# A change to a kernel

A Trainium2 kernel in raw Bass. Each change is traced through the code before it is run; then its result is given, and at the end why.

## The inputs

From the reference program:

~~~python
kernel_name = 'mk_decoder_preln_d4_seqx_r8_3357f6'
~~~

The reference program's inputs, by name, type and shape:

~~~text
x: float32 [8, 128, 128]
ctx_1024: float32 [8, 128, 128]
mask_BxSxS2_bf0: bool [8, 128, 128]
L0_attn_Wq: float32 [128, 1024]
L0_attn_Wkv: float32 [128, 64]
L0_attn_null_kv: float32 [64]
L0_attn_Wout: float32 [1024, 128]
L0_xattn_Wk: float32 [128, 128]
L0_xattn_bk: float32 [128]
L0_xattn_Wq: float32 [128, 128]
L0_xattn_bq: float32 [128]
L0_xattn_Wv: float32 [128, 128]
L0_xattn_bv: float32 [128]
L0_xattn_W1: float32 [128, 512]
L0_xattn_b1: float32 [512]
L0_xattn_W2: float32 [512, 128]
L0_xattn_b2: float32 [128]
L0_ffn_w_gate: float32 [512, 128]
L0_ffn_w_up: float32 [512, 128]
L0_ffn_w_down: float32 [128, 512]
L1_attn_in_proj_w: float32 [644, 128]
L1_attn_conv_w: float32 [384, 4]
L1_attn_conv_b: float32 [384]
L1_attn_init_states: float32 [4, 64, 64]
L1_attn_dt_bias: float32 [4]
L1_attn_A_log: float32 [4]
L1_attn_D: float32 [4]
L1_attn_norm_w: float32 [256]
L1_attn_out_proj_w: float32 [128, 256]
L1_xattn_wq_w: float32 [128, 128]
L1_xattn_wq_b: float32 [128]
L1_xattn_wk_w: float32 [128, 128]
L1_xattn_wk_b: float32 [128]
L1_xattn_wv_w: float32 [128, 128]
L1_xattn_wv_b: float32 [128]
L1_xattn_wo_w: float32 [128, 128]
L1_xattn_wo_b: float32 [128]
L1_ffn_router_scale: float32 [128]
L1_ffn_router_w: float32 [128, 8]
L1_ffn_gating_w: float32 [8, 2, 256, 128]
L1_ffn_linear_w: float32 [8, 256, 128]
L1_ffn_per_expert_scale: float32 [8]
L2_attn_Wq: float32 [128, 768]
L2_attn_Wk: float32 [128, 768]
L2_attn_Wv: float32 [128, 1536]
L2_attn_Wg: float32 [128, 1536]
L2_attn_Wo: float32 [1536, 128]
L2_attn_conv_q: float32 [768, 4]
L2_attn_conv_k: float32 [768, 4]
L2_attn_conv_v: float32 [1536, 4]
L2_attn_Wgk: float32 [128, 12]
L2_attn_Wb: float32 [128, 12]
L2_attn_b_b: float32 [12]
L2_attn_A_log: float32 [12]
L2_attn_dt_bias: float32 [12]
L2_attn_g_norm_weight: float32 [128]
L2_xattn_w_q: float32 [128, 128]
L2_xattn_b_q: float32 [128]
L2_xattn_w_k: float32 [128, 128]
L2_xattn_b_k: float32 [128]
L2_xattn_w_v: float32 [128, 128]
L2_xattn_b_v: float32 [128]
L2_xattn_w_o: float32 [128, 128]
L2_xattn_b_o: float32 [128]
L2_ffn_router_w: float32 [64, 128]
L2_ffn_correction_bias: float32 [64]
L2_ffn_up_w: float32 [64, 128, 64]
L2_ffn_down_w: float32 [64, 64, 128]
L2_ffn_shared_up_w: float32 [128, 256]
L2_ffn_shared_down_w: float32 [256, 128]
L3_attn_w_r: float32 [128, 128]
L3_attn_w_k: float32 [128, 128]
L3_attn_w_v: float32 [128, 128]
L3_attn_w_g: float32 [128, 128]
L3_attn_w_o: float32 [128, 128]
L3_attn_time_maa_k: float32 [128]
L3_attn_time_maa_v: float32 [128]
L3_attn_time_maa_r: float32 [128]
L3_attn_time_maa_g: float32 [128]
L3_attn_time_decay: float32 [16]
L3_attn_time_faaaa: float32 [16]
L3_attn_ln_g: float32 [128]
L3_attn_ln_b: float32 [128]
L3_xattn_Wq: float32 [128, 128]
L3_xattn_Wk: float32 [128, 128]
L3_xattn_Wv: float32 [128, 128]
L3_xattn_Wo: float32 [128, 128]
L3_ffn_W1: float32 [8, 128, 512]
L3_ffn_b1: float32 [8, 512]
L3_ffn_W2: float32 [8, 512, 128]
L3_ffn_b2: float32 [8, 128]
L3_ffn_Wr: float32 [128, 8]
L3_ffn_br: float32 [8]
~~~

## The kernel

This version passes the check below. Parts that the changes do not touch are left out, as marked.

~~~python
import numpy as np
import concourse.bass as bass
from concourse import mybir
F32 = mybir.dt.float32
BF16 = mybir.dt.bfloat16
U8 = mybir.dt.uint8
ALU = mybir.AluOpType
ACT = mybir.ActivationFunctionType
X = mybir.AxisListType.X
B, T, D = 8, 128, 128
H, HD = 16, 8
TOK = B * T
# ... lines 13 to 48 left out
class Pack:
    def __init__(self, tile, places, loaded):
        self.tile, self.places, self.loaded = tile, places, loaded
# ... lines 52 to 63 left out
def layer_norm(nc, g, st, loads, awaited):
    norm = Norm(nc, g, st)
    with nc.Block() as block:
        @block.sync
        def _(sp):
            start_loads(sp, loads, awaited)
        @block.vector
        def _(dve):
            for half in range(2):
                norm.center(dve, half)
            for half in range(2):
                norm.variance(dve, half)
            for half in range(2):
                norm.scale(dve, half)
        @block.gpsimd
        def _(pool):
            norm.set_power(pool)
            for half in range(2):
                norm.invert(pool, half)
        @block.tensor
        def _(pe):
            for half in range(2):
                norm.turn(pe, half, g.bank[half])
        @block.scalar
        def _(act):
            for half in range(2):
                norm.square(act, half)
            for half in range(2):
                norm.keep(act, half, g.bank[half])
def start_loads(sp, loads, awaited):
    for pack, source in loads:
        sp.dma_start(pack.tile, source).then_inc(pack.loaded, 16)
    for pack in awaited:
        sp.wait_ge(pack.loaded, 16)
def turn_context(nc, g, loads):
    with Stage(nc, "context") as st:
        ctx = st.sb("ctx", [T, B, D])
        loaded, turned = st.sem("loaded"), st.sem("turned")
        with nc.Block() as block:
            @block.sync
            def _(sp):
                sp.dma_start(g.const.tile, g.dram["const"]).then_inc(g.const.loaded, 16)
                sp.dma_start(g.x[:], g.dram["x"].rearrange("b t d -> t b d")).then_inc(g.x_loaded, 16)
                sp.dma_start(ctx[:], g.dram["ctx_1024"].rearrange("b t d -> t b d")).then_inc(loaded, 16)
                for pack, source in loads:
                    sp.dma_start(pack.tile, source).then_inc(pack.loaded, 16)
                sp.dma_start(g.mask8[:], g.dram["mask"].rearrange("b q k -> q b k")).then_inc(g.mask_loaded, 16)
            @block.tensor
            def _(pe):
                pe.wait_ge(g.const.loaded, 16)
                pe.wait_ge(loaded, 16)
                for half in range(2):
                    for j in range(4):
                        last = nc.tensor.transpose(g.bank[half][:, j * T:(j + 1) * T], ctx[:, 4 * half + j, :], g.ident)
                    last.then_inc(turned, 1)
            @block.scalar
            def _(act):
                for half in range(2):
                    act.wait_ge(turned, half + 1)
                    nc.scalar.activation(g.ctxT[:, half * HALF:(half + 1) * HALF], g.bank[half][:], ACT.Copy)
            @block.vector
            def _(dve):
                dve.wait_ge(g.const.loaded, 16)
                dve.wait_ge(g.x_loaded, 16)
                nc.vector.tensor_copy(g.ident_bf[:], g.ident)
                nc.vector.tensor_copy(g.causal_bf[:, 0, :], g.const["neg_causal"])
                nc.vector.tensor_copy(g.shifted_bf[:, 0, :], g.const["neg_shifted"])
                nc.vector.tensor_reduce(g.in_group[:], g.const["head"].rearrange("p (i r) -> p r i", r=4), X, ALU.add)
            @block.gpsimd
            def _(pool):
                nc.gpsimd.memset(g.ones_slots[:], 0.0)
                pool.drain()
                for s in range(4):
                    nc.gpsimd.memset(g.ones_slots[:, s, s * HD:(s + 1) * HD], 1.0)
def multi_query_attention(nc, g, w, st):
    NH, DH, Q = 16, 64, 4
# ... lines 140 to 153 left out
        st.sem(s) for s in ("proj", "kept_even", "kept_odd", "kv_made", "null_made", "null_kept"))
# ... lines 155 to 157 left out
        st.sem(s) for s in names)
    bank = g.bank
    with nc.Block() as block:
        @block.gpsimd
        def _(pool):
            nc.gpsimd.memset(kv[:, :, DH:DH + 1], 1.0)
        @block.tensor
        def _(pe):
            pe.wait_ge(w.loaded, 16)
# ... lines 167 to 187 left out
        def _(act):
            for m in range(0, 2 * (NH // 2 + 1), 2):
                act.wait_ge(proj, m + 1)
                dst = qT[:, m // 2, :] if m // 2 < NH // 2 else kvT[:]
                nc.scalar.activation(dst[:, 0:HALF], bank[m % 6][:], ACT.Copy).then_inc(kept_even, 1)
        @block.vector
        def _(dve):
            for m in range(1, 2 * (NH // 2 + 1), 2):
                dve.wait_ge(proj, m + 1)
                dst = qT[:, m // 2, :] if m // 2 < NH // 2 else kvT[:]
                nc.vector.tensor_copy(dst[:, HALF:TOK], bank[m % 6][:]).then_inc(kept_odd, 1)
            dve.wait_ge(kv_made, 1)
            nc.vector.tensor_copy(kv[:, :, 0:DH], rows_of(bank[6][:], B))
            dve.wait_ge(null_made, 1)
            nc.vector.tensor_copy(null_q[:], bank[7][:, 0:NH]).then_inc(null_kept, 1)
            dve.wait_ge(null_made, 2)
            nc.vector.tensor_copy(null_score[:], rows_of(bank[7][:, 0:B * NH], B))
# ... lines 205 to 208 left out
    with nc.Block() as block:
        @block.gpsimd
        def _(pool):
            def stage(n, u):
# ... lines 213 to 216 left out
            def step(i, r):
                if has_unit(i, r, -2, PER) and (r + 2) % UN == 0:
                    m, n, u, q, e = unit_of(i, r + 2)
                    stage(n, u)
# ... lines 221 to 227 left out
            stage(0, 0)
# ... lines 229 to 280 left out
        def _(act):
            def stage(n, u):
# ... lines 283 to 285 left out
            def step(i, r):
                if has_unit(i, r, -2, PER) and (r + 2) % UN == 0:
                    m, n, u, q, e = unit_of(i, r + 2)
                    stage(n, u)
# ... lines 290 to 294 left out
                if has_unit(i, r, 0, PER):
                    m, n, u, q, e = unit_of(i, r)
                    act.wait_ge(centered, done(m))
                    nc.scalar.activation(p[:, e, :], p[:, e, :], ACT.Exp, scale=SCALE).then_inc(exped, 1)
# ... lines 299 to 304 left out
            stage(0, 0)
# ... lines 306 to 341 left out
class Norm:
    def __init__(self, nc, g, st):
        self.nc, self.g = nc, g
        (self.centered, self.squared, self.var_ready, self.rstd_ready, self.h_ready, self.turned, self.hT_kept,
         self.power_set) = (st.sem("norm_" + s) for s in ("centered", "squared", "var_ready", "rstd_ready", "h_ready",
                                                          "turned", "hT_kept", "power_set"))
        self.total, self.mean, self.sq, self.sumsq, self.var, self.rstd, self.power = g.norm_scratch
    def center(self, dve, half):
        nc, g, b = self.nc, self.g, slice(4 * half, 4 * half + 4)
        nc.vector.tensor_reduce(self.total[:, b], g.x[:, b, :], X, ALU.add)
        dve.drain()
        nc.vector.tensor_scalar(self.mean[:, b], self.total[:, b], 1.0 / D, None, ALU.mult)
        dve.drain()
        nc.vector.tensor_tensor(g.h[:, b, :], g.x[:, b, :], bc(self.mean[:, b], 2, D),
                                ALU.subtract).then_inc(self.centered, 1)
    def square(self, act, half):
        b = slice(4 * half, 4 * half + 4)
        act.wait_ge(self.centered, half + 1)
        self.nc.scalar.activation(self.sq[:, b, :], self.g.h[:, b, :], ACT.Square).then_inc(self.squared, 1)
    def variance(self, dve, half, eps=1e-5):
        nc, b = self.nc, slice(4 * half, 4 * half + 4)
        dve.wait_ge(self.squared, half + 1)
        nc.vector.tensor_reduce(self.sumsq[:, b], self.sq[:, b, :], X, ALU.add)
        dve.drain()
        nc.vector.tensor_scalar(self.var[:, b], self.sumsq[:, b], 1.0 / D, eps, ALU.mult, ALU.add).then_inc(self.var_ready, 1)
    def set_power(self, pool):
        self.nc.gpsimd.memset(self.power[:], -0.5).then_inc(self.power_set, 1)
    def invert(self, pool, half):
        b = slice(4 * half, 4 * half + 4)
        pool.wait_ge(self.power_set, 1)
        pool.wait_ge(self.var_ready, half + 1)
        self.nc.gpsimd.tensor_tensor(self.rstd[:, b], self.var[:, b], self.power[:, b], ALU.pow).then_inc(self.rstd_ready, 1)
    def scale(self, dve, half):
        nc, g, b = self.nc, self.g, slice(4 * half, 4 * half + 4)
        dve.wait_ge(self.rstd_ready, half + 1)
        nc.vector.tensor_tensor(g.h[:, b, :], g.h[:, b, :], bc(self.rstd[:, b], 2, D), ALU.mult).then_inc(self.h_ready, 1)
    def turn(self, pe, half, bank):
        pe.wait_ge(self.h_ready, half + 1)
        for j in range(4):
            last = self.nc.tensor.transpose(bank[:, j * T:(j + 1) * T], self.g.h[:, 4 * half + j, :], self.g.ident)
        last.then_inc(self.turned, 1)
    def keep(self, act, half, bank):
        act.wait_ge(self.turned, half + 1)
        self.nc.scalar.activation(self.g.hT[:, half * HALF:(half + 1) * HALF], bank[:], ACT.Copy).then_inc(self.hT_kept, 1)
def small_head_attention(nc, g, w, st, scale, keys_from, mask=None, mask_source=None, out_weight=None):
    PAIRS = 2 * B
    norm = Norm(nc, g, st)
# ... lines 389 to 397 left out
        st.sem(s) for s in ("cleared", "shift_ready", "mask_ready", "q_made", "q_kept", "k_made", "k_kept", "k_kept_too",
                            "kT_kept", "v_made", "v_kept", "biased", "scored", "centered", "exped", "turned", "pT_kept",
                            "mixed", "raw_kept", "sums_turned", "inverted", "widened", "spread", "normed", "projected",
                            "added"))
    bank = g.bank
# ... lines 403 to 411 left out
    with nc.Block() as block:
        @block.sync
        def _(sp):
            start_loads(sp, st.loads, [])
        @block.gpsimd
        def _(pool):
            norm.set_power(pool)
# ... lines 419 to 421 left out
            pool.wait_ge(w.loaded, 16)
# ... lines 423 to 426 left out
            norm.invert(pool, 0)
            norm.invert(pool, 1)
# ... lines 429 to 442 left out
        def _(pe):
# ... lines 444 to 452 left out
            def make_queries(half):
                pe.wait_ge(norm.hT_kept, half + 1)
# ... lines 455 to 477 left out
            def turn(P):
# ... lines 479 to 514 left out
            pe.wait_ge(w.loaded, 16)
# ... lines 516 to 518 left out
            norm.turn(pe, 0, hT_bank[0])
# ... lines 520 to 524 left out
            norm.turn(pe, 1, hT_bank[1])
# ... lines 526 to 528 left out
            for P in range(PAIRS + 4):
# ... lines 530 to 538 left out
                if P < PAIRS:
                    turn(P)
# ... lines 541 to 543 left out
        def _(act):
            def keep_keys():
                act.wait_ge(shift_ready, 1)
                act.wait_ge(k_made, 1)
                for r in range(4):
                    nc.scalar.activation(ks[:, r, 0:HALF], k_bank[0][:], ACT.Identity, bias=shift[:, r:r + 1],
                                         scale=g.in_group[:, r:r + 1]).then_inc(k_kept, 1)
# ... lines 551 to 558 left out
            def weigh(P):
                for m in (2 * P, 2 * P + 1):
                    act.wait_ge(centered, m + 1)
                    nc.scalar.activation(p[:, m % 4, :], p[:, m % 4, :], ACT.Exp, scale=scale).then_inc(exped, 1)
            def keep(P):
                n = P // 2
                if P % 2 == 0 and n >= 2:
                    act.wait_ge(mixed, n - 1)
                for e in range(2):
                    act.wait_ge(turned, 2 * P + e + 1)
                    nc.scalar.activation(pT[:, n % 2, 2 * (P % 2) + e, :], tps[e][:], ACT.Copy).then_inc(pT_kept, 1)
# ... lines 570 to 574 left out
            norm.square(act, 0)
            norm.square(act, 1)
            if not keys_here:
                keep_keys()
            norm.keep(act, 0, hT_bank[0])
# ... lines 580 to 583 left out
            norm.keep(act, 1, hT_bank[1])
# ... lines 585 to 587 left out
            for P in range(PAIRS + 1):
                if P < PAIRS:
                    weigh(P)
# ... lines 591 to 594 left out
                if P < PAIRS:
                    keep(P)
        @block.vector
        def _(dve):
            def center(P):
# ... lines 600 to 609 left out
            def invert(n):
                dve.wait_ge(sums_turned, n + 1)
                if n >= 2:
                    dve.wait_ge(widened, n - 1)
                nc.vector.reciprocal(inv[:, n % 2, :], rows_of(mix_part(n, TURNED), H)[:, :, 0]).then_inc(inverted, 1)
# ... lines 615 to 623 left out
            norm.center(dve, 0)
            norm.center(dve, 1)
            norm.variance(dve, 0)
            norm.variance(dve, 1)
            norm.scale(dve, 0)
            norm.scale(dve, 1)
            for P in range(PAIRS + 4):
                n = P // 2
                if P < PAIRS:
                    center(P)
                if P % 2 == 1 and n - 2 >= 0 and out_weight is not None:
                    add(n - 2)
                if P % 2 == 1 and 1 <= n <= B:
                    invert(n - 1)
# ... lines 638 to 640 left out
def cross_attention(nc, g, w, st):
    small_head_attention(nc, g, w, st, HD ** -0.5, g.ctxT, out_weight=w["wo"])
def masked_cross_attention(nc, g, w, st):
    mask = st.sb("mask", [T, B, T], BF16)
    small_head_attention(nc, g, w, st, HD ** -0.5, g.ctxT, lambda n: mask[:, n, :], (mask, g.mask8), out_weight=w["wo"])
def attention_with_mlp(nc, g, w, st):
    NJ = 4
    bank = g.bank
# ... lines 649 to 669 left out
        def _(act):
            for m in range(2 * NJ):
                j, half = m % NJ, m // NJ
                act.wait_ge(up, m + 1)
                nc.scalar.activation(hid[:, j, half * HALF:(half + 1) * HALF], bank[m % 6][:], ACT.Gelu,
                                     bias=w["b1"][:, j:j + 1]).then_inc(kept, 1)
        @block.vector
        def _(dve):
            nc.vector.tensor_tensor(g.x[:], g.x[:], bc(w["b2"], 1, B), ALU.add)
            dve.drain()
            for half in range(2):
                b = slice(4 * half, 4 * half + 4)
                dve.wait_ge(down, half + 1)
                nc.vector.tensor_tensor(g.x[:, b, :], g.x[:, b, :], rows_of(bank[6 + half][:], 4), ALU.add)
class SoftmaxRouter:
    E = 8
    def __init__(self, nc, g, w, st):
        self.nc, self.g, self.w = nc, g, w
        E = self.E
        self.combine = st.sb("combine", [T, B, E])
        self.logit, self.best, self.keep = st.sb("logit", [T, B, E]), st.sb("best", [T, B, 8]), st.sb("keep", [T, B, E])
        self.total, self.combT = st.sb("total", [T, B]), st.sb("combT", [E, TOK])
# ... lines 692 to 695 left out
    def tensor(self, pe):
        nc, g, w = self.nc, self.g, self.w
        for b in range(B):
            last = nc.tensor.matmul(g.bank[7][:, b * self.E:(b + 1) * self.E], g.hT[:, b * T:(b + 1) * T], w["router"],
                                    start=True, stop=True)
        last.then_inc(self.made, 1)
    def turn_weights(self, pe):
        nc, g = self.nc, self.g
        pe.wait_ge(self.routed, 1)
        for b in range(B):
            last = nc.tensor.transpose(g.bank[6 + b // 4][0:self.E, (b % 4) * T:(b % 4 + 1) * T], self.combine[:, b, :],
# ... lines 707 to 715 left out
    def scalar(self, act):
        act.wait_ge(self.centered, 1)
        self.nc.scalar.activation(self.logit[:], self.logit[:], ACT.Exp).then_inc(self.exped, 1)
    def keep_weights(self, act):
        act.wait_ge(self.combine_turned, 1)
        for half in range(2):
            last = self.nc.scalar.activation(self.combT[:, half * HALF:(half + 1) * HALF],
                                             self.g.bank[6 + half][0:self.E, :], ACT.Copy)
        last.then_inc(self.combT_kept, 1)
    def vector(self, dve):
        nc, g, w, E = self.nc, self.g, self.w, self.E
        logit, best, keep, total = self.logit, self.best, self.keep, self.total
        dve.wait_ge(self.made, 1)
        nc.vector.tensor_tensor(logit[:], rows_of(g.bank[7][:, 0:B * E], B), bc(w["br"], 1, B), ALU.add)
        dve.drain()
        for b in range(B):
            nc.vector.max(best[:, b, :], logit[:, b, :])
        dve.drain()
        nc.vector.tensor_tensor(keep[:], logit[:], best[:, :, 1:2].to_broadcast([T, B, E]), ALU.is_ge)
        dve.drain()
        nc.vector.tensor_tensor(logit[:], logit[:], best[:, :, 0:1].to_broadcast([T, B, E]),
                                ALU.subtract).then_inc(self.centered, 1)
        dve.wait_ge(self.exped, 1)
        nc.vector.tensor_tensor(keep[:], keep[:], logit[:], ALU.mult)
        dve.drain()
        nc.vector.tensor_reduce(total[:], keep[:], X, ALU.add)
        dve.drain()
        nc.vector.reciprocal(total[:], total[:])
        dve.drain()
        nc.vector.tensor_tensor(self.combine[:], keep[:], bc(total[:], 2, E), ALU.mult).then_inc(self.routed, 1)
# ... lines 746 to 750 left out
class RenormedRouter:
    E = 8
    def __init__(self, nc, g, w, st):
        self.nc, self.g, self.w = nc, g, w
        E = self.E
        self.combine = st.sb("combine", [T, B, E])
        self.sq, self.meansq, self.rms = st.sb("sq", [T, B, D]), st.sb("meansq", [T, B]), st.sb("rms", [T, B])
        self.power, self.router = st.sb("power", [T, B]), st.sb("router", [D, E])
        self.logit, self.best, self.keep = st.sb("logit", [T, B, E]), st.sb("best", [T, B, 8]), st.sb("keep", [T, B, E])
        self.total, self.fix = st.sb("total", [T, B]), st.sb("fix", [T, B])
        self.power_set, self.squared, self.rms_ready, self.router_ready, self.made, self.centered, self.exped = (
            st.sem(s) for s in ("power_set", "squared", "rms_ready", "router_ready", "made", "centered", "exped"))
    def gpsimd(self, pool):
        nc = self.nc
        nc.gpsimd.memset(self.power[:], -0.5).then_inc(self.power_set, 1)
        pool.wait_ge(self.power_set, 1)
        pool.wait_ge(self.squared, 1)
        nc.gpsimd.tensor_tensor(self.rms[:], self.meansq[:], self.power[:], ALU.pow).then_inc(self.rms_ready, 1)
    def tensor(self, pe):
        nc, g = self.nc, self.g
        pe.wait_ge(self.router_ready, 1)
        for b in range(B):
            last = nc.tensor.matmul(g.bank[7][:, b * self.E:(b + 1) * self.E], g.hT[:, b * T:(b + 1) * T], self.router[:],
                                    start=True, stop=True)
        last.then_inc(self.made, 1)
# ... lines 776 to 784 stand in the diff
        nc.vector.tensor_tensor(self.sq[:], g.h[:], g.h[:], ALU.mult)
        dve.drain()
# ... lines 787 to 792 stand in the diff
        dve.drain()
        for b in range(B):
            nc.vector.max(best[:, b, :], logit[:, b, :])
        dve.drain()
        nc.vector.tensor_tensor(keep[:], logit[:], best[:, :, 1:2].to_broadcast([T, B, E]), ALU.is_ge)
        dve.drain()
        nc.vector.tensor_tensor(logit[:], logit[:], best[:, :, 0:1].to_broadcast([T, B, E]),
                                ALU.subtract).then_inc(self.centered, 1)
        dve.wait_ge(self.exped, 1)
        nc.vector.tensor_tensor(keep[:], keep[:], logit[:], ALU.mult)
        dve.drain()
        nc.vector.tensor_reduce(total[:], keep[:], X, ALU.add)
        dve.drain()
        nc.vector.tensor_scalar(fix[:], total[:], 0.0, None, ALU.is_le)
        dve.drain()
        nc.vector.tensor_tensor(total[:], total[:], fix[:], ALU.add)
        dve.drain()
        nc.vector.reciprocal(total[:], total[:])
        dve.drain()
        nc.vector.tensor_tensor(keep[:], keep[:], bc(total[:], 2, E), ALU.mult)
        dve.drain()
        nc.vector.tensor_tensor(self.combine[:], keep[:], bc(w["expert_scale"], 1, B), ALU.mult)
def route_grouped_top8(nc, g, w, st, combine):
    E, G = 64, 8
    bank = g.bank
    score, biased, chosen = st.sb("score", [T, B, E]), st.sb("biased", [T, B, E]), st.sb("chosen", [T, B, E])
    rest = st.sb("rest", [T, B, E])
    top1, top2, count = st.sb("top1", [T, B * G]), st.sb("top2", [T, B * G]), st.sb("count", [T, B * G])
    gsum, gbest, gkeep = st.sb("gsum", [T, B, G]), st.sb("gbest", [T, B, 8]), st.sb("gkeep", [T, B * G])
    best, total = st.sb("best", [T, B, 8]), st.sb("total", [T, B])
    made, sigmoid_ready = st.sem("made"), st.sem("sigmoid_ready")
    groups = lambda t: t[:].rearrange("p b (g e) -> p (b g) e", e=G)
    with nc.Block() as block:
        @block.tensor
        def _(pe):
            pe.wait_ge(w.loaded, 16)
            for b in range(B):
                last = nc.tensor.matmul(bank[0][:, b * E:(b + 1) * E], g.hT[:, b * T:(b + 1) * T], w["router"],
                                        start=True, stop=True)
            last.then_inc(made, 1)
        @block.scalar
        def _(act):
            act.wait_ge(made, 1)
            nc.scalar.activation(score[:], rows_of(bank[0][:], B), ACT.Sigmoid).then_inc(sigmoid_ready, 1)
        @block.vector
        def _(dve):
# ... lines 839 to 864 left out
            for b in range(B):
                nc.vector.max(best[:, b, :], biased[:, b, :])
            dve.drain()
            for b in range(B):
                nc.vector.match_replace(rest[:, b, :], best[:, b, :], biased[:, b, :], NEG)
# ... lines 870 to 874 left out
            nc.vector.tensor_reduce(total[:], chosen[:], X, ALU.add)
            dve.drain()
            nc.vector.tensor_scalar(total[:], total[:], 1e-20, None, ALU.add)
            dve.drain()
            nc.vector.reciprocal(total[:], total[:])
            dve.drain()
            nc.vector.tensor_scalar(total[:], total[:], 2.5, None, ALU.mult)
            dve.drain()
            nc.vector.tensor_tensor(combine[:, :, 0:E], chosen[:], bc(total[:], 2, E), ALU.mult)
def squared_experts(nc, g, w, st, combine, widths):
    UN = len(widths)
    bank = g.bank
# ... lines 887 to 890 left out
        st.sem(s) for s in ("staged", "hidden", "part", "weighed", "scaled", "turned", "aT_kept", "summed", "added"))
# ... lines 892 to 981 left out
            credit(dve, scaled, added)
            pipeline(dve, step, PER, LAG)
def many_experts(nc, g, w, st):
    combine = st.sb("combine", [T, B, 68])
    with nc.Block() as block:
        @block.gpsimd
        def _(pool):
            nc.gpsimd.memset(combine[:, :, 64:68], 1.0)
    route_grouped_top8(nc, g, w, st, combine)
# ... lines 991 to 997 stand in the diff
    up, out = bank[0:4], bank[4:6]
    UNITS = 2 * E
# ... lines 1000 to 1007 stand in the diff
            def project_up(m):
                half, ex, u = unit(m)
                for j in range(2 * TILES):
                    if m >= 1:
                        freed = activated if j < TILES else gated
                        pe.wait_ge(freed, TILES * (m - 1) + j % TILES + 1)
                    at = (2 * TILES * ex + j) * 128
                    nc.tensor.matmul(up[j][:], w["up"][:, at:at + 128], g.hT[:, half * HALF:(half + 1) * HALF],
                                     start=True, stop=True).then_inc(hidden, 1)
            def project_down(m):
                half, ex, u = unit(m)
                pe.wait_ge(gated, TILES * (m + 1))
                if m >= 2:
                    pe.wait_ge(added, m - 1)
                for b in range(4):
                    for j in range(TILES):
                        at = (TILES * ex + j) * D
# ... lines 1025 to 1041 stand in the diff
                        act.wait_ge(gated, TILES * (m - 2) + j + 1)
                    nc.scalar.activation(act_out[:, u, j, :], up[j][:], ACT.Gelu_apprx_tanh).then_inc(activated, 1)
        @block.vector
        def _(dve):
            def gate(m):
                half, ex, u = unit(m)
                if m >= 2:
                    dve.wait_ge(summed, m - 1)
                for j in range(TILES):
                    dve.wait_ge(activated, TILES * m + j + 1)
                    dve.wait_ge(hidden, 2 * TILES * m + TILES + j + 1)
                    nc.vector.tensor_tensor(aT[:, u, j, :], up[TILES + j][:], act_out[:, u, j, :],
                                            ALU.mult).then_inc(gated, 1)
            def weigh(m):
                half, ex, u = unit(m)
                dve.wait_ge(summed, m + 1)
                dve.drain()
                for b in range(4):
                    seq = 4 * half + b
                    last = nc.vector.scalar_tensor_tensor(g.x[:, seq, :], out[u][:, b * D:(b + 1) * D],
# ... lines 1062 to 1076 stand in the diff
    rows_loaded, rows_turned, shift_kept, hidden, activated, summed, added = (
        st.sem(s) for s in ("rows_loaded", "rows_turned", "shift_kept", "hidden", "activated", "summed", "added"))
    up, out = bank[0:4], bank[4:6]
    UNITS, LATE = 2 * E, 3
    bias_at = w.places["b1"][0]
# ... lines 1082 to 1087 stand in the diff
                "o (a b) -> (o a) b", a=E * TILES)).then_inc(rows_loaded, 16)
        @block.tensor
        def _(pe):
            def project_up(m):
                half, ex, u = unit(m)
                for j in range(TILES):
                    if m >= 1:
                        pe.wait_ge(activated, TILES * (m - 1) + j + 1)
                    at = (TILES * ex + j) * 128
                    nc.tensor.matmul(up[j][:], w["up"][:, at:at + 128], g.hT[:, half * HALF:(half + 1) * HALF],
                                     start=True, stop=True).then_inc(hidden, 1)
            def project_down(m):
                half, ex, u = unit(m)
                pe.wait_ge(activated, TILES * (m + 1))
                if m >= 2:
                    pe.wait_ge(added, m - 1)
                for b in range(4):
                    for j in range(TILES):
                        at = (TILES * ex + j) * D
                        last = nc.tensor.matmul(out[u][:, b * D:(b + 1) * D], aT[:, u, j, b * T:(b + 1) * T],
# ... lines 1108 to 1117 stand in the diff
                if m == LATE:
                    route.turn_weights(pe)
                project_down(m)
                if m == LATE:
# ... lines 1122 to 1133 stand in the diff
                    act.wait_ge(hidden, TILES * m + j + 1)
                    nc.scalar.activation(aT[:, u, j, :], up[j][:], ACT.Gelu,
                                         bias=shift[:, TILES * ex + j:TILES * ex + j + 1]).then_inc(activated, 1)
                if m == LATE + 1:
                    route.keep_weights(act)
        @block.vector
        def _(dve):
            def weigh(m):
                half, ex, u = unit(m)
                dve.wait_ge(summed, m + 1)
                dve.drain()
                for b in range(4):
                    seq = 4 * half + b
                    last = nc.vector.scalar_tensor_tensor(g.x[:, seq, :], out[u][:, b * D:(b + 1) * D],
# ... lines 1148 to 1153 stand in the diff
                if m == LATE:
                    dve.drain()
                    route.add_biases(dve)
def ternary_ffn(nc, g, w, st):
    INNER = 512
    bank = g.bank
    mats = ("gate", "up", "down")
    rowsum = st.sb("rowsum", [128, 3])
    unit, unit_inv = st.sb("unit", [128, 3]), st.sb("unit_inv", [128, 3])
# ... lines 1163 to 1167 left out
        st.sem(s) for s in ("summed", "means", "quantised", "turned", "hqT_kept"))
    with nc.Block() as block:
        @block.tensor
        def _(pe):
            pe.wait_ge(summed, 1)
            nc.tensor.matmul(bank[2][:, 0:3], g.const["ones"], rowsum[:], start=True, stop=True).then_inc(means, 1)
            for half in range(2):
                pe.wait_ge(quantised, 1)
                for j in range(4):
                    last = nc.tensor.transpose(g.bank_bf[half][:, j * T:(j + 1) * T], hq[:, 4 * half + j, :],
                                               g.ident_bf[:])
                last.then_inc(turned, 1)
        @block.scalar
        def _(act):
            for half in range(2):
                act.wait_ge(turned, half + 1)
                nc.scalar.activation(hqT[:, half * HALF:(half + 1) * HALF], g.bank_bf[half][:, 0:HALF], ACT.Copy)
        @block.vector
        def _(dve):
            dve.wait_ge(w.loaded, 16)
# ... lines 1188 to 1221 left out
        st.sem(s) for s in ("hidden", "silu_ready", "rounded", "prod_turned", "prodT_kept", "made", "added"))
    gate, up, tps, out = bank[0:2], bank[2:4], g.bank_bf[4:6], bank[6:8]
# ... lines 1224 to 1226 left out
    with nc.Block() as block:
        @block.tensor
        def _(pe):
            def step(i, r):
                if has_unit(i, r, 0, PER):
                    n, u = sequence(i, r)
                    pe.wait_ge(rounded, done(n - 2))
                    for at, j in ((gate[u], 0), (up[u], 1)):
# ... lines 1235 to 1255 left out
        def _(act):
            def step(i, r):
                if has_unit(i, r, 0, PER):
# ... lines 1259 to 1261 left out
                    nc.scalar.activation(gated[:, u, :], gate[u][:], ACT.Silu,
                                         scale=gate_scale[:, bass.ds(n, 1)]).then_inc(silu_ready, 1)
# ... lines 1264 to 1299 left out
def time_mix(nc, g, w, st):
    bank = g.bank
# ... lines 1302 to 1305 left out
    v, gate = st.sb("v", [T, B, D]), st.sb("gate", [T, B, D])
# ... lines 1307 to 1309 left out
        st.sem(s) for s in ("bonus_ready", "projT", "proj", "blended", "rates", "powers", "powers_ready"))
    hT3 = rows_of(g.hT[:], B)
    vh = rows_of(g.region_a[:, 0:2 * H * (D + HD)], 2)
    with nc.Block() as block:
        @block.gpsimd
        def _(pool):
            pool.wait_ge(w.loaded, 16)
            nc.gpsimd.tensor_tensor(bonus[:], bc(g.ident, 1, H), bc(w["bonus"], 2, T), ALU.mult).then_inc(bonus_ready, 1)
            nc.gpsimd.memset(vh[:], 0.0)
        @block.vector
        def _(dve):
            dve.wait_ge(w.loaded, 16)
# ... lines 1322 to 1355 left out
        def _(act):
            act.wait_ge(w.loaded, 16)
            nc.scalar.activation(rate[:], w["decay"], ACT.Exp).then_inc(rates, 1)
            act.wait_ge(powers, 1)
            nc.scalar.activation(weight[:], weight[:], ACT.Exp, scale=-1.0).then_inc(powers_ready, 1)
# ... lines 1361 to 1363 left out
            for half in range(2):
                act.wait_ge(proj, 3 + half)
                nc.scalar.activation(gate[:, 4 * half:4 * half + 4, :], rows_of(bank[6 + half][:], 4), ACT.Silu)
# ... lines 1367 to 1372 left out
        st.sem(x) for x in ("oT_kept", "o_made", "staged", "staged_too", "scored", "decayed", "summed", "var_ready", "rstd_ready", "y_ready", "y_turned",
                            "yT_kept", "made", "added"))
# ... lines 1375 to 1380 left out
    with nc.Block() as block:
        @block.gpsimd
        def _(pool):
            def stage(n, u):
                nc.gpsimd.tensor_tensor(rs[:, u, 0:H // 2, :], bc(rT[:, bass.ds(n * T, T)], 1, H // 2),
                                        bc(g.const["head"][:, 0:H // 2], 2, T), ALU.mult).then_inc(staged, 1)
            def step(i, r):
                if has_unit(i, r, -3, PER) and (r + 3) % UN == 0:
                    m, n, u, q, e = unit_of(i, r + 3)
                    pool.wait_ge(scored, done(UN * (n - 2) + UN - 1))
                    stage(n, u)
# ... lines 1392 to 1397 left out
            stage(0, 0)
# ... lines 1399 to 1437 left out
        def _(act):
            def stage(n, u):
# ... lines 1440 to 1442 left out
                for h in range(H // 2, H):
                    last = nc.scalar.activation(rs[:, u, h, :], rT[:, bass.ds(n * T, T)], ACT.Copy,
                                                scale=g.const["head"][:, h:h + 1])
                last.then_inc(staged_too, 1)
            def step(i, r):
# ... lines 1448 to 1451 left out
                if has_unit(i, r, -2, PER) and (r + 2) % UN == 0:
                    m, n, u, q, e = unit_of(i, r + 2)
                    act.wait_ge(summed, done(UN * (n - 2) + UN - 1))
                    stage(n, u)
# ... lines 1456 to 1461 left out
            stage(0, 0)
            pipeline(act, step, PER, LAG)
        @block.vector
        def _(dve):
# ... lines 1466 to 1481 left out
            def norm_outputs(n, u):
# ... lines 1483 to 1490 left out
                nc.vector.tensor_tensor(y[:, u, :], y[:, u, :], gate[:, n, :], ALU.mult).then_inc(y_ready, 1)
# ... lines 1492 to 1510 left out
def softplus_tail(nc, dve, e, u, log_u, fix):
    nc.vector.tensor_scalar(u, u, -1.0, None, ALU.add)
    dve.drain()
    nc.vector.tensor_scalar(fix, u, 0.0, None, ALU.is_equal)
    dve.drain()
    nc.vector.tensor_tensor(u, u, fix, ALU.add)
    nc.vector.tensor_tensor(log_u, log_u, fix, ALU.add)
# ... lines 1518 to 1522 left out
def state_space(nc, g, w, st):
    NH, DH, DS, TAPS = 4, 64, 64, 4
    DI = NH * DH
    bank = g.bank
# ... lines 1527 to 1529 left out
    dt, e, u1, log_u, fix = (st.sb(x, [T, B, NH]) for x in ("dt", "e", "u1", "log_u", "fix"))
# ... lines 1531 to 1533 left out
        st.sem(x) for x in ("proj", "raw_kept", "convolved", "z_made", "z_kept", "dt_made", "pads_set", "abs_ready",
                            "e_ready", "u_ready", "log_ready", "rate_ready"))
    with nc.Block() as block:
        @block.gpsimd
        def _(pool):
            nc.gpsimd.memset(raw[:, :, :, 0:TAPS - 1], 0.0).then_inc(pads_set, 1)
        @block.tensor
        def _(pe):
            pe.wait_ge(w.loaded, 16)
# ... lines 1543 to 1562 left out
        def _(act):
            act.wait_ge(w.loaded, 16)
            nc.scalar.activation(rate[:], w["a_log"], ACT.Exp).then_inc(rate_ready, 1)
            act.wait_ge(abs_ready, 1)
            nc.scalar.activation(e[:], e[:], ACT.Exp, scale=-1.0).then_inc(e_ready, 1)
# ... lines 1568 to 1583 left out
        def _(dve):
            dve.wait_ge(w.loaded, 16)
# ... lines 1586 to 1594 left out
            softplus_tail(nc, dve, e[:], u1[:], log_u[:], fix[:])
# ... lines 1596 to 1618 left out
    sq, meansq, rstd, power = st.sb("sq", [T, DI]), st.sb("meansq", [T, 2]), st.sb("rstd", [T, 2]), st.sb("power", [T, 1])
    yT = st.sb("yT", [128, 2, 2, T])
    staged, exponents, prods, decay_ready, pairs, summed, y_made, rms_ready, y_ready, y_turned, yT_kept, made, added = (
        st.sem(x) for x in ("staged", "exponents", "prods", "decay_ready", "pairs", "summed", "y_made", "rms_ready", "y_ready",
                            "y_turned", "yT_kept", "made", "added"))
# ... lines 1624 to 1629 left out
    with nc.Block() as block:
        @block.gpsimd
        def _(pool):
            def step(i, r):
# ... lines 1634 to 1640 left out
                if has_unit(i, r, 2, PER):
                    n, u = sequence(i, r - 2)
                    pool.wait_ge(y_made, done(n))
                    nc.gpsimd.tensor_tensor(rstd[:, u:u + 1], meansq[:, u:u + 1], power[:], ALU.pow).then_inc(rms_ready, 1)
# ... lines 1645 to 1706 left out
        def _(dve):
            def step(i, r):
# ... lines 1709 to 1730 left out
                if has_unit(i, r, 1, PER):
# ... lines 1732 to 1741 left out
                    nc.vector.tensor_reduce(meansq[:, u:u + 1], sq[:], X, ALU.add)
                    dve.drain()
                    nc.vector.tensor_scalar(meansq[:, u:u + 1], meansq[:, u:u + 1], 1.0 / DI, 1e-5, ALU.mult,
# ... lines 1745 to 1747 left out
def delta_rule(nc, g, w, st):
    NH, DK, DV, TAPS, G, NB = 12, 64, 128, 4, 4, 32
# ... lines 1750 to 1753 left out
    bank, banks = g.bank, g.banks
# ... lines 1755 to 1757 left out
    rate, beta, e, u1, log_u, fix = (st.sb(x, [T, B, NH]) for x in ("rate", "beta", "e", "u1", "log_u", "fix"))
# ... lines 1759 to 1765 left out
    gate = from_spare(B * G * DV).rearrange("p (b d) -> p b d", b=B)
# ... lines 1767 to 1840 left out
    with nc.Block() as block:
# ... lines 1842 to 1919 left out
        def _(pe):
# ... lines 1921 to 2086 left out
            pe.wait_ge(w.loaded, 16)
# ... lines 2088 to 2131 left out
        def _(act):
            def scale_taps(M):
# ... lines 2134 to 2141 left out
                if M in pool_tiles:
# ... lines 2143 to 2146 left out
                    for i in range(3):
                        nc.scalar.activation(tap_scratch(M, i), projected(M), ACT.Copy, scale=taps[:, i:i + 1])
                nc.scalar.activation(tile_of(M), projected(M), ACT.Copy, scale=taps[:, 3:4]).then_inc(tapped, 1)
# ... lines 2150 to 2157 left out
            def keep_gate(k):
# ... lines 2159 to 2161 left out
                nc.scalar.activation(gate[:, n, :], bank_gate[n % 2], ACT.Silu).then_inc(gate_kept, 1)
# ... lines 2163 to 2175 left out
            def scale_values(k):
# ... lines 2177 to 2181 left out
                for h in range(G):
                    last = nc.scalar.activation(R[:, n, h, :], bank_values[u][:, h * DV:(h + 1) * DV], ACT.Copy,
                                                scale=unscale[:, n, h:h + 1])
# ... lines 2185 to 2215 left out
            def square(k):
                act.wait_ge(o_made, k + 1)
                after(act, var_ready, k)
                nc.scalar.activation(osq, flat(bank_out[k % 2]), ACT.Square).then_inc(squares_ready, 1)
# ... lines 2220 to 2223 left out
            act.wait_ge(w.loaded, 16)
# ... lines 2225 to 2229 left out
            nc.scalar.activation(e[:], e[:], ACT.Exp, scale=-1.0).then_inc(e_ready, 1)
            nc.scalar.activation(beta[:], beta[:], ACT.Exp, scale=-1.0).then_inc(beta_kept, 1)
# ... lines 2232 to 2247 left out
            for hg in range(GROUPS):
# ... lines 2249 to 2269 left out
                for s in range(B + 2):
# ... lines 2271 to 2281 left out
                    if 1 <= s <= B:
                        square(k - 1)
# ... lines 2284 to 2288 left out
        def _(dve):
# ... lines 2290 to 2400 left out
            def gate_outputs(k):
# ... lines 2402 to 2404 left out
                for h in range(G):
                    last = nc.vector.scalar_tensor_tensor(y[:, h, :], bank_out[u][:, h * DV:(h + 1) * DV], rstd[:, u, h:h + 1],
                                                          gate[:, n, h * DV:(h + 1) * DV], ALU.mult, ALU.mult)
# ... lines 2408 to 2421 left out
            def finish_rates():
                dve.wait_ge(log_ready, 1)
                softplus_tail(nc, dve, e[:], u1[:], log_u[:], fix[:])
# ... lines 2425 to 2428 left out
            dve.wait_ge(w.loaded, 16)
# ... lines 2430 to 2474 left out
                    if more and s <= B and s % 2 == 1:
                        tap(M, 2)
                    if more and s < B and s % 2 == 0:
                        tap(M + 1 if s else first + B + 4, 0)
                    if more and s == 6:
                        keep_norms(hg + 1)
STAGES = [
    ("L0_attn", multi_query_attention), ("L0_xattn", attention_with_mlp), ("L0_ffn", ternary_ffn),
    ("L1_attn", state_space), ("L1_xattn", cross_attention), ("L1_ffn", gated_experts),
# ... lines 2484 to 2489 stand in the diff
    g.banks = nc.alloc_psum_tensor("banks", [128, 8, HALF], F32)
    g.bank = [g.banks[:, n, :] for n in range(8)]
    g.bank_bf = [t[:].bitcast(BF16) for t in g.bank]
    sb = nc.alloc_sbuf_tensor
    g.x, g.h = sb("x", [T, B, D], F32), sb("h", [T, B, D], F32)
    g.hT, g.ctxT = sb("hT", [D, TOK], F32), sb("ctxT", [D, TOK], F32)
    g.ident_bf = sb("ident_bf", [T, T], BF16)
    g.causal_bf, g.shifted_bf = sb("causal_bf", [T, 1, T], BF16), sb("shifted_bf", [T, 1, T], BF16)
    g.in_group, g.ones_slots = sb("in_group", [128, 4], F32), sb("ones_slots", [T, 4, 32], F32)
    g.mask8 = sb("mask8", [T, B, T], U8)
    g.mask_loaded = nc.alloc_semaphore("mask_loaded")
    g.norm_scratch = [sb(f"norm_{n}", [T, B] + [D] * (n == "squares"), F32)
                      for n in ("total", "mean", "squares", "sumsq", "var", "rstd", "power")]
# ... lines 2503 to 2531 left out
    late = {"L1_attn": ["L2_attn"], "L2_xattn": ["L2_ffn", "L3_attn", "L3_xattn", "L3_ffn"]}
    late = {at: [n for n in names if n in packs] if at in packs else [] for at, names in late.items()}
    g.ident = g.const["ident"]
    early = [name for name, _ in run if not any(name in names for names in late.values())]
    early.insert(3, "tables")
    packs["tables"] = g.tables
    turn_context(nc, g, [(packs[n], dram[n]) for n in early])
    tables_from = next((name for name, _ in run if name in [n for n, _ in STAGES[3:]]), None)
    for name, stage in run:
# ... lines 2541 to 2547 stand in the diff
        @block.sync
        def _(sp):
            sp.dma_start(out.rearrange("b t d -> t b d"), g.x[:]).then_inc(stored, 16)
            sp.wait_ge(stored, 16)
def constants():
    r, c = np.arange(128)[:, None], np.arange(128)[None, :]
    f = np.float32
    return [
        ("ident", np.eye(128, dtype=f)),
# ... lines 2557 to 2612 left out
def pieces_of(i):
# ... lines 2614 to 2617 left out
    return {
# ... lines 2619 to 2634 left out
        "L0_ffn": [("gate", i["L0_ffn_w_gate"].T), ("up", i["L0_ffn_w_up"].T),
# ... lines 2636 to 2677 left out
~~~

## The check

Each version is built for the chip and then run in the instruction-level simulator with its race detector on. The run must end, and the outputs must be finite and agree with the reference within bounds. A version can fail by a data race, a semaphore race, a deadlock, NaN or inf, wrong values, a read of memory that it has not written, or a refusal by the build. The simulator fills memory that was never written with NaN and refuses most reads of bytes that still belong to an earlier tile. The race detector takes semaphore waits and drains, with what follows from them, as order. Queue order serves between TensorE's matmuls and transposes, except in the row-tile case below; on another engine it does not order a compute instruction's write after an earlier compute instruction's read, whatever the distance. It also counts as data races, when nothing orders them, two engines on one PSUM bank and 32-partition quadrant, reads included; two matmuls from different row tiles of one tiling mode into one bank and quadrant; and two Pool instructions in which different Q7 cores both read or both write the same 16 partitions, the cores being counted from each operand's start partition. A wait on an engine's compute instruction covers its earlier compute instructions. Most reads of SBUF or PSUM bytes last written under another tensor's name are refused, padding included.

## Change 1, to the kernel above

~~~diff
--- before.py
+++ after.py
@@ -776,9 +776,8 @@
     def scalar(self, act):
         act.wait_ge(self.centered, 1)
         self.nc.scalar.activation(self.logit[:], self.logit[:], ACT.Exp).then_inc(self.exped, 1)
-    def vector(self, dve):
-        nc, g, w, E = self.nc, self.g, self.w, self.E
-        logit, best, keep, total, fix, meansq = self.logit, self.best, self.keep, self.total, self.fix, self.meansq
+    def square_rows(self, dve):
+        nc, g, w, meansq = self.nc, self.g, self.w, self.meansq
         dve.wait_ge(w.loaded, 16)
         nc.vector.tensor_scalar(self.router[:], w["router"], w["router_scale"], float(D) ** -0.5,
                                 ALU.mult, ALU.mult).then_inc(self.router_ready, 1)
@@ -787,6 +786,9 @@
         nc.vector.tensor_reduce(meansq[:], self.sq[:], X, ALU.add)
         dve.drain()
         nc.vector.tensor_scalar(meansq[:], meansq[:], 1.0 / D, 1e-6, ALU.mult, ALU.add).then_inc(self.squared, 1)
+    def vector(self, dve):
+        nc, g, w, E = self.nc, self.g, self.w, self.E
+        logit, best, keep, total, fix = self.logit, self.best, self.keep, self.total, self.fix
         dve.wait_ge(self.rms_ready, 1)
         dve.wait_ge(self.made, 1)
         nc.vector.tensor_tensor(logit[:], rows_of(g.bank[7][:, 0:B * E], B), bc(self.rms[:], 2, E), ALU.mult)
@@ -991,7 +993,7 @@
     squared_experts(nc, g, w, st, combine, [HALF] * 8 + [256])
 def gated_experts(nc, g, w, st):
     E, TILES = 8, 2
-    route = RenormedRouter(nc, g, w, st)
+    norm, route = Norm(nc, g, st), RenormedRouter(nc, g, w, st)
     bank = g.bank
     act_out, aT = st.sb("act_out", [128, 2, TILES, HALF]), st.sb("aT", [128, 2, TILES, HALF])
     hidden, activated, gated, summed, added = (st.sem(s) for s in ("hidden", "activated", "gated", "summed", "added"))
@@ -1000,8 +1002,14 @@
     def unit(m):
         return m // E, m % E, m % 2
     with nc.Block() as block:
+        @block.sync
+        def _(sp):
+            start_loads(sp, st.loads, [])
         @block.gpsimd
         def _(pool):
+            norm.set_power(pool)
+            norm.invert(pool, 0)
+            norm.invert(pool, 1)
             route.gpsimd(pool)
         @block.tensor
         def _(pe):
@@ -1025,17 +1033,28 @@
                         last = nc.tensor.matmul(out[u][:, b * D:(b + 1) * D], aT[:, u, j, b * T:(b + 1) * T],
                                                 w["down"][:, at:at + D], start=(j == 0), stop=(j == TILES - 1))
                 last.then_inc(summed, 1)
+            pe.wait_ge(w.loaded, 16)
+            norm.turn(pe, 0, bank[6])
+            pe.wait_ge(norm.hT_kept, 1)
+            project_up(0)
+            norm.turn(pe, 1, out[0])
+            pe.wait_ge(norm.hT_kept, 2)
             route.tensor(pe)
-            project_up(0)
             for m in range(UNITS):
                 if m + 1 < UNITS:
                     project_up(m + 1)
                 project_down(m)
         @block.scalar
         def _(act):
-            route.scalar(act)
+            norm.square(act, 0)
+            norm.square(act, 1)
+            norm.keep(act, 0, bank[6])
             for m in range(UNITS):
                 half, ex, u = unit(m)
+                if m == 1:
+                    norm.keep(act, 1, out[0])
+                if m == 2:
+                    route.scalar(act)
                 for j in range(TILES):
                     act.wait_ge(hidden, 2 * TILES * m + j + 1)
                     if m >= 2:
@@ -1062,15 +1081,22 @@
                                                           route.combine[:, seq, ex:ex + 1], g.x[:, seq, :],
                                                           ALU.mult, ALU.add)
                 last.then_inc(added, 1)
+            norm.center(dve, 0)
+            norm.center(dve, 1)
+            norm.variance(dve, 0)
+            norm.variance(dve, 1)
+            norm.scale(dve, 0)
+            norm.scale(dve, 1)
+            route.square_rows(dve)
+            gate(0)
             route.vector(dve)
-            for m in range(UNITS):
+            for m in range(1, UNITS):
                 gate(m)
-                if m >= 1:
-                    weigh(m - 1)
+                weigh(m - 1)
             weigh(UNITS - 1)
 def wide_experts(nc, g, w, st):
     E, TILES = 8, 4
-    route = SoftmaxRouter(nc, g, w, st)
+    norm, route = Norm(nc, g, st), SoftmaxRouter(nc, g, w, st)
     bank = g.bank
     rows, shift = st.sb("rows", [E * TILES, 128]), st.sb("shift", [128, E * TILES])
     aT = st.sb("aT", [128, 2, TILES, HALF])
@@ -1082,6 +1108,11 @@
     def unit(m):
         return m // E, m % E, m % 2
     with nc.Block() as block:
+        @block.gpsimd
+        def _(pool):
+            norm.set_power(pool)
+            norm.invert(pool, 0)
+            norm.invert(pool, 1)
         @block.sync
         def _(sp):
             sp.dma_start(rows[:], g.dram["L3_ffn"][0:1, bias_at:bias_at + E * TILES * 128].rearrange(
@@ -1108,10 +1139,14 @@
                                                 w["down"][:, at:at + D], start=(j == 0), stop=(j == TILES - 1))
                 last.then_inc(summed, 1)
             pe.wait_ge(w.loaded, 16)
-            route.tensor(pe)
-            project_up(0)
             pe.wait_ge(rows_loaded, 16)
             nc.tensor.transpose(bank[6][:, 0:E * TILES], rows[:], g.ident[0:E * TILES, 0:E * TILES]).then_inc(rows_turned, 1)
+            norm.turn(pe, 0, out[0])
+            pe.wait_ge(norm.hT_kept, 1)
+            project_up(0)
+            norm.turn(pe, 1, out[1])
+            pe.wait_ge(norm.hT_kept, 2)
+            route.tensor(pe)
             for m in range(UNITS):
                 if m + 1 < UNITS:
                     project_up(m + 1)
@@ -1122,12 +1157,17 @@
                     route.weigh_biases(pe)
         @block.scalar
         def _(act):
-            route.scalar(act)
             act.wait_ge(rows_turned, 1)
             nc.scalar.activation(shift[:], bank[6][:, 0:E * TILES], ACT.Copy).then_inc(shift_kept, 1)
             act.wait_ge(shift_kept, 1)
+            norm.square(act, 0)
+            norm.square(act, 1)
+            norm.keep(act, 0, out[0])
+            norm.keep(act, 1, out[1])
             for m in range(UNITS):
                 half, ex, u = unit(m)
+                if m == 1:
+                    route.scalar(act)
                 if m >= 2:
                     act.wait_ge(summed, m - 1)
                 for j in range(TILES):
@@ -1148,6 +1188,12 @@
                                                           route.combine[:, seq, ex:ex + 1], g.x[:, seq, :],
                                                           ALU.mult, ALU.add)
                 last.then_inc(added, 1)
+            norm.center(dve, 0)
+            norm.center(dve, 1)
+            norm.variance(dve, 0)
+            norm.variance(dve, 1)
+            norm.scale(dve, 0)
+            norm.scale(dve, 1)
             route.vector(dve)
             for m in range(UNITS):
                 weigh(m)
@@ -2484,6 +2530,7 @@
     ("L2_attn", delta_rule), ("L2_xattn", cross_attention), ("L2_ffn", many_experts),
     ("L3_attn", time_mix), ("L3_xattn", masked_cross_attention), ("L3_ffn", wide_experts),
 ]
+NORM_INSIDE = [cross_attention, masked_cross_attention, attention_with_mlp, gated_experts, wide_experts]
 def build(nc, dram, out, layouts, first=0, last=12):
     g = Net()
     g.dram = dram
@@ -2541,7 +2588,7 @@
         with Stage(nc, name) as st:
             st.loads = [(packs[n], dram[n]) for n in late.get(name, [])]
             awaited = [g.tables] if name == tables_from else []
-            if stage not in (cross_attention, masked_cross_attention, attention_with_mlp):
+            if stage not in NORM_INSIDE:
                 layer_norm(nc, g, st, st.loads, awaited)
             stage(nc, g, packs[name], st)
     with nc.Block() as block:
~~~

### Trace

1. The hunks in order.
- `RenormedRouter.vector` is split: `square_rows` (router, sq, meansq; `router_ready`, `squared`) and `vector` (the rest).
- `gated_experts` gains `Norm`, a sync block `start_loads(sp, st.loads, [])`, and Pool norm calls.
- Gated PE: `norm.turn` into `bank[6]` and `out[0]` (bank 4), waits on `hT_kept`, `project_up(0)` moved before `route.tensor`.
- Gated ACT: squares, keeps from `bank[6]` and `out[0]`, `route.scalar` at m == 2.
- Gated DVE: norm calls, `square_rows`, `gate(0)`, `route.vector`, loop from m = 1.
- `wide_experts` gains `Norm` and a Pool block; PE turns into `out[0]`, `out[1]` (banks 4, 5); the `rows` transpose comes first; ACT runs `route.scalar` at m == 1; DVE gains norm calls.
- `NORM_INSIDE` drops the separate `layer_norm` block for both stages.

2. What leaves with `layer_norm`? Its sync part did `start_loads(sp, loads, awaited)`. `late` has keys `L1_attn` and `L2_xattn` only, so `st.loads` is empty for `L1_ffn` and `L3_ffn`. `tables_from` is the first run name in `STAGES[3:]`, `L1_attn` with first = 0, so `awaited` is empty too. The block boundary between norm and experts also goes; everything it ordered now needs a semaphore, taken below. `Stage.sem` is left out; `small_head_attention` shows `Norm` built inside a stage, and it is now built once per stage, not twice.

3. Gated, can the queues lock? Norm chain: center gives `centered` 1, 2; ACT squares give `squared` 1, 2; variance gives `var_ready`; Pool inverts give `rstd_ready`; scale gives `h_ready` 1, 2. No step needs PE. PE turns half 0 (`turned` 1), ACT keeps (`hT_kept` 1), `project_up(0)` gives `hidden` 1 to 4 with no waits. Turn 1 gives `turned` 2. ACT m = 0 waits `hidden` 1, 2, gives `activated` 1, 2, then at m = 1 keeps half 1 (`hT_kept` 2). `route.tensor` waits `router_ready`, from `square_rows`, which needs only `w.loaded`; `made` = 1. DVE `gate(0)` waits `activated` 1, 2 and `hidden` 3, 4: `gated` = 2. `project_up(1)` waits `activated` 1, 2 and `gated` 1, 2, all met. This is why `gate(0)` must precede `route.vector`, and it does.

4. Gated, further trips. `route.vector` waits `rms_ready` (Pool, after `squared`) and `made`, raises `centered`, waits `exped`. ACT m = 1 needs `hidden` 5, 6 from `project_up(1)`, then at m = 2 runs `route.scalar`, which needs only `centered`: `exped` = 1. ACT m = 2 then waits `hidden` 9 and `gated` 1. `project_up(2)` waits `activated` 3, 4 and `gated` 3, 4; `gate(1)` follows `route.vector`, which has its `exped` already. `project_down(0)` needs `gated` 2. `weigh(0)` needs `summed` 1. `project_down(2)` waits `added` 1. Last trip: `gate(15)` waits `summed` 14, `weigh(14)`, `weigh(15)` waits 16. Gates 0 to 15 and weighs 0 to 15 each run once. No cycle.

5. Gated, data order on `g.hT` and banks. `project_up(0)` has half = 0 and reads `hT[:, 0:HALF]` after `hT_kept` 1; ACT's later write is the other half. `route.tensor` reads all of `hT` after `hT_kept` 2. Bank 4: PE writes by turn 1, ACT reads after `turned` 2, `project_down(0)` rewrites it after `pe.wait_ge(norm.hT_kept, 2)`. Bank 6 is read by ACT once after `turned` 1 and not reused in the printed lines. Bank 7 is read by DVE after `made`. ACT reads banks 0, 1, 4, 6 and DVE banks 2, 3, 7, and 4 only after `summed`. The fp32 transposes into bank 4 do not disturb `project_down`, whose first matmul per block has `start=(j == 0)`.

6. Gated, neighbours on DVE. Does `square_rows` read `g.h` too early? Before the change the block boundary ordered `scale` before `tensor_tensor(self.sq[:], g.h[:], g.h[:], ALU.mult)`. Now DVE issues: `scale(1)`, which writes `g.h[:, 4:8, :]` with `.then_inc(self.h_ready, 1)`; `dve.wait_ge(w.loaded, 16)`; the `tensor_scalar` into `self.router`; then the read of `g.h[:]`. The diff context ends at the `router_ready` line 784, and line 785 of the listing is the `sq` instruction, so no drain lies between. DVE never waits on `h_ready`; only `norm.turn` on PE does. `w.loaded` is a DMA semaphore that says nothing about `scale`. The Trainium skill, "VectorE: DVE Perf Modes", warns that the per-op flush does not make a same-engine read after write safe, and that the vendor's compiler treats it as needing a semaphore; it also measured that one intervening DVE op removed the stale read on the chip. The detector, however, takes waits and drains as order and grants queue order to TensorE. One instruction in between is neither. The write of `g.h` by `scale` (both halves, since the last drain is in `variance(1)`) and the read in `square_rows` are therefore unordered. The check's wording names write after read explicitly for other engines and is less explicit on read after write at distance two, which leaves some doubt.

7. Other DVE neighbours in gated. `scale` rewrites `g.h` that ACT's square read: `variance` waited `squared`, closed. `scale` reads what `center` wrote: drains in `variance` follow. `center` reads `g.x`, `weigh` writes it after `dve.drain()`. `weigh(0)` reads `route.combine` after its own drain. On Pool, `route.gpsimd` uses its own `power` tile and waits `power_set`; consecutive Pool operands all start at partition 0, so cores match.

8. Wide, can the queues lock? PE transposes `rows` (`rows_turned`), ACT copies `shift`, waits `shift_kept`, squares both halves; PE turn 0, keep 0, `project_up(0)` (`hidden` 1 to 4), turn 1, keep 1, `route.tensor` (`made`). ACT m = 0 gives `activated` 4. DVE `route.vector` raises `centered` after `made`; ACT runs `route.scalar` at m = 1, needing nothing later. `weigh(0)` waits `summed` 1, from `project_down(0)` at `activated` 4. At m = 3 `turn_weights` waits `routed`, long raised. Each wait is met.

9. Wide, banks and data. Banks 4 and 5 are rewritten by `project_down(0)` and `(1)` after `hT_kept` 2. Bank 6: ACT's read into `shift` precedes `act.wait_ge(shift_kept, 1)`, and `turn_weights` follows `hT_kept`, so it is ordered. Bank 7: DVE's read is followed by a drain, then `routed`. `SoftmaxRouter.vector` does not read `g.h`, and begins with a wait on `made`, which follows `h_ready` 2 through PE. `weigh_biases` and `add_biases` are left out and unchanged in position.

10. Weighing. No new SBUF beyond existing scratch, no illegal operand, no deadlock, wide is ordered. The one open pair is in `L1_ffn`: `scale` writing `g.h` and `square_rows` reading it on DVE with no drain or wait, present on every schedule. The forecast is a data race there; should the detector accept that read, nothing else found would fail.

Verdict before the run: it fails with a data race (chance of passing: 27 in 100).

### Result

The version failed with a data race.

~~~text
RaceCondition: Single-core race (core 0)
READ(h) without proper synchronization with prior op WRITE(h) which is DVE instruction #710, but this READ is only synchronized with DVE instructions through #709.
Prior Instruction I-5654 : DVE TensorTensor wait:S[L1_ffn_norm_rstd_ready]>=1 out=[dt.float32@h_set:[[1024, 128], [1, 512]]] in=[dt.float32@h_set:[[1024, 128], [1, 512]], dt.float32@norm_rstd_set:[[8, 128], [1, 4], [0, 128]]] op=AluOpType.mult  update:S[L1_ffn_norm_h_ready]++1
Current Instruction I-5659 : DVE TensorTensor out=[dt.float32@L1_ffn_sq_set:[[1024, 128], [1, 1024]]] in=[dt.float32@h_set:[[1024, 128], [1, 1024]], dt.float32@h_set:[[1024, 128], [1, 1024]]] op=AluOpType.mult 
~~~

## Trying a fix

Step 6 found this fault. The prior write #710 (I-5654, waiting on `rstd_ready` 1) is `scale(0)`; the read I-5659 is the `sq` instruction of `square_rows`, covering both halves. A drain directly before that read orders `scale(0)` and `scale(1)`, and leaves `router_ready` ahead of it.

~~~diff
--- before.py
+++ after.py
@@ -782,4 +782,5 @@
         nc.vector.tensor_scalar(self.router[:], w["router"], w["router_scale"], float(D) ** -0.5,
                                 ALU.mult, ALU.mult).then_inc(self.router_ready, 1)
+        dve.drain()
         nc.vector.tensor_tensor(self.sq[:], g.h[:], g.h[:], ALU.mult)
         dve.drain()
~~~

The drain stands after both `scale` instructions and before the only printed DVE read of the whole of `g.h` in the merged block, so both halves are ordered. It waits on nothing from another engine and adds no semaphore or SBUF, so it cannot lock. The remaining risk is a later fault that the stop in `L1_ffn` hid, in the gated units or in `wide_experts`; the printed waits there look complete. Chance of passing: 88 in 100.

The patched version passed the check.

The run confirms that `dve.drain()` before the `sq` read closes the race and that nothing behind it fails in the simulator; the patched version was not run on a chip. It cures the fault. The drain also covers the router `tensor_scalar`, which the read does not need. The printed lines show no second place to mend.

## Why change 1 failed

The check's rule decides: waits and drains order DVE instructions, while queue position and an instruction in between do not. Before the change the end of the `layer_norm` block protected the read. Harm on a chip is unclear: in the measurement that step 6 cites, one intervening op removed the stale read, and here two instructions follow half 0's write and one follows half 1's.

The trace in hindsight. The forecast was right, by the right cause: step 6 decided it. Two claims are false. Step 2 says that everything the block boundary ordered now needs a semaphore; a drain also orders two accesses on one engine, as the patch shows. Step 3 says that `gate(0)` must precede `route.vector`. `route.vector` needs `exped`, and ScalarE reaches `route.scalar` after `hidden` 5 and 6, which `project_up(1)` raises after waiting only for `activated` 1 and 2, so the other order would not lock either. Step 5 also omits bank 5 (`out[1]`) from DVE's reads after `summed`. The result settles the doubt in steps 6 and 10: the detector refuses a DVE read after a DVE write across intervening instructions. The patched version, differing by one drain, supports the conclusions of steps 3 to 5 and 7 to 9 (no lock, no other race) in the simulator only. Step 2 rested on left-out lines (`Stage.sem`, and how `run` is built from `first`), step 9 on the unprinted `weigh_biases` and `add_biases`. No second fault was named, and none showed.

To carry over. When a stage's separate block is folded into the block that consumes its output, list the pairs of accesses to the same bytes that the block boundary ordered, at least one of the two a write, and with them the PSUM bank, row-tile and Pool pairs that the check also counts. For a pair on one engine, find a drain between them, or a wait that follows from the completion of the earlier access or of a later compute instruction of that engine; for a pair across engines, find such a wait. Between TensorE's matmuls and transposes queue order serves, except for two matmuls from different row tiles of one tiling mode into one bank and quadrant. On the other engines a wait that does not follow from the earlier access, or an instruction in between, is not order for the race detector.
